# A change to a kernel

A Trainium2 kernel in raw Bass. Each change is traced through the code before it is run; then its result is given, and at the end why.

## The inputs

The reference program's inputs, by name, type and shape:

~~~text
x: float32 [4, 256, 256]
fside_BxSxS_0: float32 [4, 256, 256]
cond_512: float32 [4, 64]
L0_cond_w: float32 [256]
L0_cond_u: float32 [256]
L0_attn_Wq: float32 [2048, 256]
L0_attn_bq: float32 [2048]
L0_attn_Wk: float32 [512, 256]
L0_attn_bk: float32 [512]
L0_attn_Wv: float32 [512, 256]
L0_attn_bv: float32 [512]
L0_attn_Wo: float32 [256, 2048]
L0_attn_bo: float32 [256]
L0_attn_key_weights: float32 [32]
L0_cond2_w: float32 [256]
L0_cond2_u: float32 [256]
L0_ffn_gate_w: float32 [8, 256]
L0_ffn_w_gate: float32 [8, 256, 176]
L0_ffn_w_up: float32 [8, 256, 176]
L0_ffn_w_down: float32 [8, 176, 256]
L0_ffn_shgate_w: float32 [256]
L0_ffn_shw_gate: float32 [256, 352]
L0_ffn_shw_up: float32 [256, 352]
L0_ffn_shw_down: float32 [352, 256]
L1_cond_w: float32 [256]
L1_cond_u: float32 [256]
L1_attn_w1: float32 [320, 256]
L1_attn_b1: float32 [320]
L1_attn_conv_w: float32 [320, 320, 4]
L1_attn_conv_b: float32 [320]
L1_attn_wa: float32 [320, 320]
L1_attn_ba: float32 [320]
L1_attn_wx: float32 [320, 320]
L1_attn_bx: float32 [320]
L1_attn_lam: float32 [320]
L1_attn_w2: float32 [256, 320]
L1_attn_b2: float32 [256]
L1_cond2_w: float32 [256]
L1_cond2_u: float32 [256]
L1_ffn_wg: float32 [256, 8]
L1_ffn_fc1_w: float32 [8, 256, 1024]
L1_ffn_fc1_b: float32 [8, 1024]
L1_ffn_fc2_w: float32 [8, 1024, 256]
L1_ffn_fc2_b: float32 [8, 256]
L2_cond_w: float32 [256]
L2_cond_u: float32 [256]
L2_attn_Wq: float32 [256, 2048]
L2_attn_Wk: float32 [256, 2048]
L2_attn_Wv: float32 [256, 2048]
L2_attn_Wo: float32 [2048, 256]
L2_attn_bo: float32 [256]
L2_cond2_w: float32 [256]
L2_cond2_u: float32 [256]
L2_ffn_weight: float32 [256, 256]
L2_ffn_scale_weight: float32 [256]
L2_ffn_bias: float32 [256]
L3_cond_w: float32 [256]
L3_cond_u: float32 [256]
L3_attn_time_decay: float32 [256]
L3_attn_time_first: float32 [256]
L3_attn_time_mix_k: float32 [1, 1, 256]
L3_attn_time_mix_v: float32 [1, 1, 256]
L3_attn_time_mix_r: float32 [1, 1, 256]
L3_attn_Wk: float32 [256, 256]
L3_attn_Wv: float32 [256, 256]
L3_attn_Wr: float32 [256, 256]
L3_attn_Wo: float32 [256, 256]
L3_cond2_w: float32 [256]
L3_cond2_u: float32 [256]
L3_ffn_gate_w: float32 [8, 256]
L3_ffn_w_gate: float32 [8, 256, 176]
L3_ffn_w_up: float32 [8, 256, 176]
L3_ffn_w_down: float32 [8, 176, 256]
L3_ffn_sw_gate: float32 [256, 704]
L3_ffn_sw_up: float32 [256, 704]
L3_ffn_sw_down: float32 [704, 256]
L3_ffn_shared_gate_w: float32 [256, 1]
~~~

## The kernel

This version passes the check below. Parts that the changes do not touch are left out, as marked.

~~~python
from contextlib import ExitStack
import numpy as np
import concourse.bass as bass
from concourse import mybir
P = 128
NB, T, C = 4, 256, 256
NT = NB * T
CH = C // P
HALF = NT // 2
NL = 8
NP = CH * NB
TOGETHER = ((0,), (1,), (2, 3), (4,), (5, 6, 7))
HD = 64
L0_PAIRS, L0_GROUP = 4, 4
NE, EH = 8, 176
L0_SH, L3_SH = 352, 704
R1, TAPS = 320, 4
FF, CAP = 1024, 256
SLOTS = NE * CAP
L2_PAIRS = 16
F32 = mybir.dt.float32
U32 = mybir.dt.uint32
ALU = mybir.AluOpType
ACT = mybir.ActivationFunctionType
AX_X = mybir.AxisListType.X
# ... lines 26 to 38 left out
class Steps:
    def __init__(self, eng, sem):
        self.eng, self.sem, self.base, self.n = eng, sem, 0, 0
    def mark(self, ins):
        self.n += 1
        return ins.then_inc(self.sem, 1)
    def wait(self):
        self.eng.wait_ge(self.sem, self.base + self.n)
    def link(self, ins):
        self.mark(ins)
        self.wait()
    def enter(self, i, per):
        self.kept = self.base + self.n
        self.base, self.n, self.per = self.kept + i * per, 0, per
    def leave(self, count):
        assert self.n == self.per, (self.n, self.per)
        self.base, self.n = self.kept + count * self.per, 0
def build_program(nc, io, stages=8):
    outer = ExitStack()
    def sem(name):
        return outer.enter_context(nc.semaphore(name))
    def keep(name, shape, dt=F32):
        return outer.enter_context(nc.sbuf_tensor(name, shape, dt))
    xT = keep("xT", [P, CH, NT])
    xin = keep("xin", [P, CH, NT])
# ... lines 64 to 69 left out
    ident = keep("ident", [P, P])
# ... lines 71 to 77 left out
    dve_steps_sem, act_steps_sem, pool_steps_sem = sem("dve_steps"), sem("act_steps"), sem("pool_steps")
    uk_ready = sem("uk_ready")
    euk_ready = sem("euk_ready")
    scans_ready = sem("scans_ready")
    sums_ready = sem("sums_ready")
    sig_ready = sem("sig_ready")
    xin_ready = sem("xin_ready")
    sub_ready = sem("sub_ready")
    exp_ready = sem("exp_ready")
    steps = {"dve": Steps(nc.vector, dve_steps_sem), "act": Steps(nc.scalar, act_steps_sem),
             "pool": Steps(nc.gpsimd, pool_steps_sem)}
    dstep, astep, pstep = steps["dve"], steps["act"], steps["pool"]
    def need(eng, semaphore, count):
        if not isinstance(count, int) or count > 0:
            eng.wait_ge(semaphore, count)
# ... lines 93 to 102 left out
        for kind, src, back in ((0, ekv, ekv_back), (1, ek, ek_back)):
# ... lines 104 to 107 left out
    def piece_act(act, l, i, k):
        act.wait_ge(uk_ready, turn_of(l, i) + 1)
        act.activation(terms[:, k, 1, :], uk[:, k, :], ACT.Exp).then_inc(euk_ready, 1)
    def piece_pool(pool, l, i, k):
        pool.wait_ge(euk_ready, turn_of(l, i) + 1)
        pool.wait_ge(scans_ready, turn_of(l, i) + 1)
        pstep.mark(pool.tensor_tensor(sums[:, k, :, :], scans[:, k, :, 0, :], scans[:, k, :, 1, :], ALU.add))
# ... lines 115 to 117 left out
    def piece_finish(dve, l, i, k):
# ... lines 119 to 122 left out
        dstep.mark(dve.tensor_tensor(part(mod[:, l % 3], i), sums[:, k, 0, :], den, ALU.mult))
# ... lines 124 to 130 left out
    def block_act(act, l):
        for i in range(NP):
            piece_act(act, l, i, i % 2)
    def block_pool(pool, l):
        for i in range(NP):
            piece_pool(pool, l, i, i % 2)
    def condition_act(act, sig):
        act.activation(sig[:, :, :], xT[:, :, :], ACT.Sigmoid).then_inc(sig_ready, 1)
    def condition_dve(dve, l, sig):
        dve.wait_ge(sig_ready, l + 1)
        dstep.wait()
        for b in range(NB):
            c = slice(b * T, (b + 1) * T)
# ... lines 144 to 150 stand in the diff
            crep = st.enter_context(nc.sbuf_tensor("crep", [P, NB, 64], F32))
            small = st.enter_context(nc.sbuf_tensor("small", [P, 8 * NB], F32))
            wexp = st.enter_context(nc.sbuf_tensor("wexp", [P, 2, 2 * NL], F32))
# ... lines 154 to 160 stand in the diff
                sp.dma_start(fside[:, :, :], io["fT"]).then_inc(s_f, 16)
                sp.dma_start(vecs[:, :], io["vecs"]).then_inc(s_vec, 16)
# ... lines 163 to 179 stand in the diff
                block_pool(pool, 0)
            @block.scalar
            def _(act):
                act.wait_ge(s_vec, 16)
                astep.link(act.activation(wexp[:, 0, :], vecs[:, 0:2 * NL], ACT.Exp))
                act.activation(wexp[:, 1, :], wexp[:, 0, :], ACT.Exp, scale=-1.0).then_inc(s_wexp, 1)
                act.wait_ge(s_fmin, 1)
                act.activation(ek[:, :, :], fmin[:, :, :], ACT.Exp).then_inc(s_ek, 1)
# ... lines 188 to 192 left out
                act.wait_ge(s_zero, 1)
                act.activation(ahead(ekv_back), back(ekv), ACT.Identity).then_inc(s_back, 1)
                block_act(act, 0)
            @block.vector
            def _(dve):
# ... lines 198 to 200 left out
                dve.tensor_reduce(small[:, 0:NB], crep[:, :, :], AX_X, ALU.add).then_inc(s_tfsum, 1)
# ... lines 202 to 210 left out
                dve.wait_ge(s_back, 1)
                block_dve(dve, 0)
    stage_first()
    def stage_l0_attn(l):
        NU = L0_GROUP * NB
        NPROJ = 4 + 2 * L0_GROUP
        with ExitStack() as st:
            def sb(name, shape, dt=F32):
                return st.enter_context(nc.sbuf_tensor(name, shape, dt))
# ... lines 220 to 246 left out
            s = {n: sem("A_" + n) for n in names}
# ... lines 248 to 263 left out
            def _(sp):
                def load_kvq(n):
                    need(sp, s["proj_done"], NPROJ * n)
                    sp.dma_start(wkvq[:, :], io["w_l0a"][n][:, 0:1536]).then_inc(s["w_kvq"], 16)
                def load_wo(n):
                    need(sp, s["wo_done"], 4 * n)
                    sp.dma_start(wo[:, :, :].rearrange("p m n -> p (m n)"),
                                 io["w_l0a"][n][:, 1536:2560]).then_inc(s["w_wo"], 16)
                def swap(n, j):
                    src, dst, done = (kraw, kswap, "swap_k") if j == 0 else (qraw, qswap, "swap_q")
# ... lines 274 to 286 left out
                sp.dma_start(rope[:, :, :], io["rope"]).then_inc(s["ld_rope"], 16)
                sp.dma_start(mask[:, :], io["mask"]).then_inc(s["ld_rope"], 16)
# ... lines 289 to 295 left out
            def _(pool):
                def rope_cos(n, j):
                    src = kraw if j == 0 else qraw
                    pool.wait_ge(s["proj_evac"], NPROJ * n + (2 if j == 0 else group(j - 1) + 2))
                    pool.wait_ge(s["rope_done"], 5 * n + j + 1)
                    pool.tensor_tensor(heads(t1[:, :], NB), heads(src[:, :], NB), cosb, ALU.mult).then_inc(s["t1_ready"], 1)
# ... lines 302 to 316 left out
                pool.memset(kz[:, :, :, :], 0.0).then_inc(s["zeroed"], 1)
# ... lines 318 to 326 left out
            def _(act):
                def evac(n, g, out, **k):
                    act.wait_ge(s["proj_done"], NPROJ * n + g + 1)
                    act.activation(out, proj_bank(g)[:, :], ACT.Identity, **k).then_inc(s["proj_evac"], 1)
# ... lines 331 to 342 left out
                def exps(c, u):
                    act.wait_ge(s["max_ready"], NU * c + u + 1)
                    for i in range(4):
                        src, dst = scores(u)[i // 2], prob(u)[i // 2]
# ... lines 347 to 350 left out
                def pt_evac(c, u):
                    act.wait_ge(s["pt_ready"], NU * c + u + 1)
                    act.activation(probT[:, u % 2, 1, :], ps_t[:, 1, 0:384], ACT.Identity).then_inc(s["pt_act"], 1)
# ... lines 354 to 400 left out
            def _(dve):
# ... lines 402 to 410 left out
                def rope_sum(n, j):
                    swapped, done, count = (kswap, "swap_k", n + 1) if j == 0 else (qswap, "swap_q", 4 * n + j)
                    dve.wait_ge(s["rope_done"], 5 * n + j + 1)
                    dve.wait_ge(s[done], 64 * count)
# ... lines 415 to 477 left out
                dve.wait_ge(s["zeroed"], 1)
# ... lines 479 to 486 left out
            def _(pe):
# ... lines 488 to 515 left out
                def turn(c, u):
                    pe.wait_ge(s["norm_done"], NU * c + u + 1)
                    pe.wait_ge(s["pt_dve"], NU * c + u + 1)
                    pe.wait_ge(s["pt_act"], NU * c + u + 1)
                    p1, p0 = prob(u)
                    for r in range(2):
                        pe.transpose(ps_t[:, r, 0:128], p0[:, r, :], ident[:, :])
                        pe.transpose(ps_t[:, r, 128:256], p1[:, r, 0:128], ident[:, :])
                        ins = pe.transpose(ps_t[:, r, 256:384], p1[:, r, 128:256], ident[:, :])
                    ins.then_inc(s["pt_ready"], 1)
# ... lines 526 to 595 left out
    def route_act(act, lt, n):
        act.wait_ge(sub_ready, n)
        act.activation(lt[:, 1, :, :], lt[:, 1, :, :], ACT.Exp).then_inc(exp_ready, 1)
    def route_dve(dve, lt, one, rank, n):
        bc = lambda v: v.unsqueeze(2).to_broadcast([P, 8, NE])
        dstep.link(dve.tensor_reduce(one[:, 2, :], lt[:, 0, :, :], AX_X, ALU.max))
        dve.tensor_tensor(lt[:, 1, :, :], lt[:, 0, :, :], bc(one[:, 2, :]), ALU.subtract).then_inc(sub_ready, 1)
# ... lines 603 to 606 left out
        for k in range(2):
            p, hot = lt[:, 1, :, :], lt[:, 2 + k, :, :]
# ... lines 609 to 617 left out
    moe_sems = {n: sem("moe_" + n) for n in moe_names}
    moe_left = {n: 0 for n in moe_names}
    def stage_moe(l, name):
        NE_CH = EH * NE // P
        NCH = NE_CH + -(-(L0_SH if name == "L0" else L3_SH) // P)
        SLOT = 4
        more = l + 1 < NL
        with ExitStack() as st:
            def sb(n, shape, dt=F32):
                return st.enter_context(nc.sbuf_tensor(name + n, shape, dt))
# ... lines 628 to 632 left out
            lt = sb("lt", [P, 4, 8, NE])
            one = sb("one", [P, 6, 8])
            wide = sig[:, :, :].rearrange("p c (t r) -> p c t r", t=8)
            rowsb = sb("rows", [P, 2, NT])
# ... lines 637 to 643 left out
            def after(eng, n, count):
                if not isinstance(count, int) or count > 0:
                    eng.wait_ge(s[n], moe_left[n] + count)
# ... lines 647 to 671 left out
            later = range(NCH // 2, NP if more else 0)
            @block.sync
            def _(sp):
                sp.dma_start(wgate[:, :, :], io[name + "_gate"]).then_inc(s["ld_gate"], 16)
                sp.dma_start(rank[:, :, :], io["rank"]).then_inc(s["ld_gate"], 16)
                def load_gu(ch, k, n):
                    after(sp, "gu_done", 2 * (ch - SLOT + 1))
                    sp.dma_start(wgu[:, k, :], io[name + "_w"][ch][:, 0:2 * C]).then_inc(s[f"gu{k}"], 16)
                def load_dn(ch, k, n):
                    after(sp, "down_done", ch - SLOT + 1)
                    sp.dma_start(wdn[:, k, :], io[name + "_w"][ch][:, 2 * C:3 * C]).then_inc(s[f"dn{k}"], 16)
# ... lines 683 to 768 left out
            def _(pe):
# ... lines 770 to 775 left out
                ins.then_inc(s["router_done"], 1)
# ... lines 777 to 785 left out
                def rows():
# ... lines 787 to 792 left out
                def down(ch, k, n):
                    after(pe, f"dn{k}", 16 * n + 16)
                    after(pe, "hid_ready", ch + 1)
                    first, last = (isinstance(ch, int) and ch == c for c in (0, NCH - 1))
# ... lines 797 to 812 left out
    def stage_l1_attn(l):
        TP = T + 6
        RC = 3
        rows = (P, P, R1 - 2 * P)
        with ExitStack() as st:
            def sb(n, shape, dt=F32):
                return st.enter_context(nc.sbuf_tensor("R_" + n, shape, dt))
# ... lines 820 to 831 left out
            ps = st.enter_context(nc.psum_tensor("R_ps", [P, 8, HALF], F32))
            names = ("ld_w1 ld_conv ld_gate ld_w2 zeroed done evac lam_ln "
                     "lam_ready a2_ready one_minus root_ready ix_ready scan_ready out_read").split()
            s = {n: sem("R_" + n) for n in names}
# ... lines 836 to 839 left out
            def _(sp):
                sp.dma_start(w1[:, :, :], io["l1_w1"]).then_inc(s["ld_w1"], 16)
                sp.dma_start(wconv[:, :, :], io["l1_conv"]).then_inc(s["ld_conv"], 16)
                sp.dma_start(wgate[:, :, :, :], io["l1_gate"]).then_inc(s["ld_gate"], 16)
                sp.dma_start(w2[:, :, :], io["l1_w2"]).then_inc(s["ld_w2"], 16)
            @block.gpsimd
            def _(pool):
# ... lines 847 to 849 left out
                pool.memset(inp[64:P, 2, :], 0.0).then_inc(s["zeroed"], 1)
# ... lines 851 to 860 left out
            def _(act):
# ... lines 862 to 865 left out
                act.wait_ge(s["zeroed"], 1)
# ... lines 867 to 943 left out
            def _(pe):
                group = [0]
                def product(pairs, n):
# ... lines 947 to 950 left out
                    for i, (w, x) in enumerate(pairs):
                        ins = pe.matmul(ps[0:n, g % 8, :], w, x, start=(i == 0), stop=(i == len(pairs) - 1))
# ... lines 953 to 955 left out
                for h in range(2):
                    for f in range(RC):
                        product([(w1[:, k, f * P:(f + 1) * P], xin[:, k, h512(h)]) for k in range(CH)], P)
                pe.wait_ge(s["ld_conv"], 16)
                for h in range(2):
                    pe.wait_ge(s["evac"], 3 * (h + 1))
                    b = slice(2 * h, 2 * h + 2)
                    for f in range(RC):
                        c = slice(f * P, f * P + rows[f])
                        product([(wconv[:, 2 * k + i, c], hid[:, i, b, 2 * k:2 * k + T]) for k in range(TAPS) for i in range(CH)]
                                + [(wconv[:, 8 + q, c], hid2[:, b, 4 * q:4 * q + T]) for q in range(2)], rows[f])
                pe.wait_ge(s["ld_gate"], 16)
                for h in range(2):
                    pe.wait_ge(s["evac"], G_CONV + 3 * (h + 1))
                    for f in range(RC):
                        c = slice(f * P, f * P + rows[f])
                        for j in range(2):
                            product([(wgate[:, j, k, c], conv[:, k, h512(h)]) for k in range(RC)], rows[f])
# ... lines 974 to 977 left out
                        product([(w2[:, k, m * P:(m + 1) * P], inp[:, k, h512(h)]) for k in range(RC)], P)
    def stage_l1_ffn(l):
        HC = FF // P
        with ExitStack() as st:
            def sb(n, shape, dt=F32):
                return st.enter_context(nc.sbuf_tensor("E_" + n, shape, dt))
            tok = sb("tok", [P, 8, C])
# ... lines 985 to 996 stand in the diff
            rows = sb("rows", [P, 16, C])
            dT = sb("dT", [P, CH, SLOTS])
# ... lines 999 to 1012 stand in the diff
                with eng.Fori(0, NE // 2) as j:
                    body(2 * j, 0, j)
                    body(2 * j + 1, 1, j)
            @block.sync
# ... lines 1017 to 1023 stand in the diff
                    sp.wait_ge(s["fc1_done"], HC // 2 * (e + 1))
                    sp.dma_start(fc1[:, k, :, :].rearrange("p a f -> p (a f)"), io["l1_fc1"][e]).then_inc(s[f"fc1_{k}"], 16)
                    sp.wait_ge(s["fc2_done"], e + 1)
                    sp.dma_start(fc2[:, k, :, :].rearrange("p a f -> p (a f)"), io["l1_fc2"][e]).then_inc(s[f"fc2_{k}"], 16)
                def store(e, k):
                    sp.wait_ge(s["eo_ready"], e + 3)
                    sp.dma_start(eo_dram[ds(e * CAP, CAP), :].rearrange("(a p) d -> p a d", p=P), eo[:, k, :, :]) \
                        .then_inc(s[f"eo_st{k}"], 16)
                for k in range(2):
                    sp.sem_inc(s[f"eo_st{k}"], 16)
                load(0, 0)
                load(1, 1)
                with sp.Fori(1, NE // 2) as j:
                    for k in range(2):
                        load(2 * j + k, k)
                        store(2 * j + k - 2, k)
                for k in range(2):
# ... lines 1041 to 1052 stand in the diff
                        piece_pool(pool, l + 1, 2 * j + k, k)
# ... lines 1054 to 1064 stand in the diff
                condition_act(act, sig)
                route_act(act, lt, 2)
                act.wait_ge(s["x_turned"], 1)
# ... lines 1068 to 1083 stand in the diff
                    for h in range(HC // 2):
                        act.wait_ge(s["fc1_done"], HC // 2 * e + h + 1 + HC)
                        for i in range(2):
                            ins = act.activation(hid[:, k, 2 * h + i, :], ps[:, h, i * CAP:(i + 1) * CAP], ACT.Gelu,
                                                 bias=fc1b[:, k, 2 * h + i:2 * h + i + 1])
                        ins.then_inc(s["gelu_done"], 1)
# ... lines 1090 to 1128 stand in the diff
                def store_rows(e, k, j):
                    piece_scans(dve, l + 1, e, k)
                    dve.wait_ge(s["fc2_done"], e + 3)
                    dve.wait_ge(s[f"eo_st{k}"], 16 * j + 16)
                    dve.tensor_tensor(eo[:, k, :, :], ps[:, 4 + k, :].rearrange("p (a d) -> p a d", a=2),
                                      fc2b[:, ds(e, 1), :].to_broadcast([P, 2, C]), ALU.add).then_inc(s["eo_ready"], 1)
# ... lines 1135 to 1140 stand in the diff
                        store_rows(2 * j + k, k, j)
                        biases(2 * j + k + 2, k)
# ... lines 1143 to 1169 stand in the diff
                        ins = pe.matmul(ps[:, 0, t * NE:(t + 1) * NE], xin[:, k, t * P:(t + 1) * P], wgate[:, k, :],
                                        start=(k == 0), stop=(k == CH - 1))
                ins.then_inc(s["router_done"], 1)
                for t in range(8):
                    for k in range(CH):
# ... lines 1175 to 1198 stand in the diff
                        pe.wait_ge(s["gelu_done"], HC // 2 * e + h + 1)
                        for i in range(2):
                            f = (2 * h + i) * P
                            for c in range(CH):
                                ins = pe.matmul(ps[:, h, i * CAP:(i + 1) * CAP], fc1[:, k, c, f:f + P],
                                                dT[:, c, ds(e * CAP, CAP)], start=(c == 0), stop=(c == CH - 1))
                        ins.then_inc(s["fc1_done"], 1)
                def down(e, k, n):
                    pe.wait_ge(s[f"fc2_{k}"], 16 * n + 16)
                    pe.wait_ge(s["gelu_done"], HC // 2 * (e + 2))
                    pe.wait_ge(s["eo_ready"], e + 1)
                    for a in range(2):
                        for h in range(HC):
# ... lines 1212 to 1218 stand in the diff
                    up(2 * j + 2, 0, j + 1)
                    down(2 * j + 1, 1, j)
# ... lines 1221 to 1231 stand in the diff
        STEPS = PER * ITER
        with ExitStack() as st:
            def sb(n, shape, dt=F32):
                return st.enter_context(nc.sbuf_tensor("K_" + n, shape, dt))
            sig = sb("sig", [P, CH, NT])
            wqkv = sb("wqkv", [P, 2, CH, 3 * P])
            wo = sb("wo", [P, 2, C])
            qT = sb("qT", [P, 2, HALF])
# ... lines 1240 to 1244 left out
            oT = sb("oT", [P, 2, HALF])
            ps_q = st.enter_context(nc.psum_tensor("K_ps_q", [P, HALF], F32))
            ps_kvp = st.enter_context(nc.psum_tensor("K_ps_kvp", [P, 2, 2, 2 * P], F32))
            ps_kv = st.enter_context(nc.psum_tensor("K_ps_kv", [P, HALF], F32))
            ps_o = st.enter_context(nc.psum_tensor("K_ps_o", [P, 2, HALF], F32))
            ps_t = st.enter_context(nc.psum_tensor("K_ps_t", [P, HALF], F32))
            ps_y = st.enter_context(nc.psum_tensor("K_ps_y", [P, HALF], F32))
            names = ("wqkv0 wqkv1 wo0 wo1 zeroed q_done q_evac kvp_done kvp_evac kv_done kv_evac o_done quot_ready "
                     "t_done t_evac y_done y_added").split()
            s = {n: sem("K_" + n) for n in names}
            block = st.enter_context(nc.Block())
            def loop(eng, step, per=0, count=None):
                for j in range(PER):
                    step(j, j, 0)
                if count:
                    assert count.n - loop.start == per, (count.n - loop.start, per)
                with eng.Fori(1, ITER) as i:
                    if count:
                        count.enter(i - 1, per)
# ... lines 1264 to 1268 left out
            def _(sp):
                def load(p, k):
                    need(sp, s["kvp_done"], 4 * (p - 1))
                    sp.dma_start(wqkv[:, k, :, :].rearrange("p a b -> p (a b)"), io["l2_wqkv"][p]).then_inc(s[f"wqkv{k}"], 16)
                    need(sp, s["y_done"], 4 * (p - 1))
                    sp.dma_start(wo[:, k, :], io["l2_wo"][p]).then_inc(s[f"wo{k}"], 16)
# ... lines 1275 to 1280 left out
            def _(pool):
                pstep.mark(pool.memset(kv[:, :, :, :], 0.0))
                pool.memset(vs[:, :, :, :, HD:HS], 1.0).then_inc(s["zeroed"], 1)
# ... lines 1284 to 1289 left out
            def _(act):
                condition_act(act, sig)
                act.wait_ge(s["zeroed"], 1)
                def step(n, j, i):
# ... lines 1294 to 1297 left out
                    for h in range(2):
                        act.wait_ge(s["kvp_done"], 2 * n + h + 1)
                        act.activation(ks[:, j % 2, 2 * h:2 * h + 2, :], ps_kvp[:, h, :, 0:P], ACT.Relu)
                        act.activation(vs[:, j % 2, 2 * h:2 * h + 2, :, 0:HD],
                                       ps_kvp[:, h, :, P:2 * P].rearrange("p a (r d) -> p a r d", r=2),
                                       ACT.Identity).then_inc(s["kvp_evac"], 1)
# ... lines 1304 to 1307 left out
                def turned(n, k):
                    act.wait_ge(s["t_done"], n + 1)
                    need(act, s["y_done"], 2 * (n - 1))
                    act.activation(oT[:, k, :], ps_t[:, :], ACT.Identity).then_inc(s["t_evac"], 1)
# ... lines 1312 to 1314 left out
            def _(dve):
# ... lines 1316 to 1318 left out
                dve.wait_ge(s["zeroed"], 1)
# ... lines 1320 to 1353 left out
            def _(pe):
# ... lines 1355 to 1386 left out
                def turn(n):
                    pe.wait_ge(s["quot_ready"], n + 1)
                    need(pe, s["t_evac"], n)
                    for t in range(4):
                        ins = pe.transpose(ps_t[:, t * P:(t + 1) * P], quot[:, t, :], ident[:, :])
                    ins.then_inc(s["t_done"], 1)
# ... lines 1393 to 1396 left out
                def step(n, j, i):
                    first = isinstance(n, int)
# ... lines 1399 to 1426 left out
    def stage_l2_ffn(l):
        with ExitStack() as st:
# ... lines 1429 to 1431 left out
            ps = st.enter_context(nc.psum_tensor("F_ps", [P, 4, HALF], F32))
            s = {n: sem("F_" + n) for n in ("ld_w", "done", "scaled")}
# ... lines 1434 to 1436 left out
            def _(sp):
                sp.dma_start(w[:, :, :], io["l2_w"]).then_inc(s["ld_w"], 16)
# ... lines 1439 to 1462 left out
    def stage_l3_attn(l):
        LOW = -1.0e38
        with ExitStack() as st:
            def sb(n, shape, dt=F32):
                return st.enter_context(nc.sbuf_tensor("V_" + n, shape, dt))
# ... lines 1468 to 1476 left out
            ps = st.enter_context(nc.psum_tensor("V_ps", [P, 8, HALF], F32))
            names = "ld_w w_exp scaled mixed done evac diff_ready exp_ready prod_ready rwkv_ready".split()
            s = {n: sem("V_" + n) for n in names}
# ... lines 1480 to 1485 left out
            def _(sp):
                sp.dma_start(w[:, :, :, :], io["l3_w"]).then_inc(s["ld_w"], 16)
# ... lines 1488 to 1495 left out
            def _(act):
# ... lines 1497 to 1499 left out
                for j, n in enumerate(("mk", "mv", "mr")):
                    for ch in range(CH):
                        act.activation(mixed[:, j, ch, :], xin[:, ch, :], ACT.Identity, scale=vec(n, ch)).then_inc(s["scaled"], 1)
# ... lines 1503 to 1514 left out
            def _(dve):
# ... lines 1516 to 1531 left out
                for ch in range(CH):
                    decayed, first, kc = rest[:, 6 + ch:7 + ch], vec("first", ch), wave(k[:, ch, :])
# ... lines 1534 to 1537 left out
                    before, after = top[:, ch, :, 0:T], top[:, ch, :, 1:T + 1]
# ... lines 1539 to 1572 left out
            def _(pe):
                pe.wait_ge(s["ld_w"], 16)
                for g in range(16):
# ... lines 1576 to 1582 left out
                    for c in range(CH):
                        src = mixed[:, j, c, half(h)] if j < 3 else r[:, c, half(h)]
                        ins = pe.matmul(ps[:, g % 8, :], w[:, j, c, m * P:(m + 1) * P], src, start=(c == 0), stop=(c == CH - 1))
                    ins.then_inc(s["done"], 1)
    def stage_last():
        with ExitStack() as st:
            stored = sem("stored")
            block = st.enter_context(nc.Block())
            @block.sync
            def _(sp):
                sp.dma_start(io["yT"], xT[:, :, :]).then_inc(stored, 16)
# ... lines 1594 to 1622 left out
def lay_out(i):
# ... lines 1624 to 1644 left out
    out["vecs"] = np.concatenate([pieces[n] for n in VEC], 1)
    inv = (f(1.0) / f(10000.0) ** (np.arange(0, HD, 2, dtype=f) / f(HD))).astype(f)
    ang = np.arange(T, dtype=f)[None, :] * inv[:, None]
    cos, sin = np.cos(ang), np.sin(ang)
    out["rope"] = np.stack([np.concatenate([cos] * 4), np.concatenate([-sin, sin] * 2)], 1).astype(f)
    out["mask"] = np.where(np.arange(T)[None, :] - P > np.arange(P)[:, None], f(NEG), f(0))
    wq = i["L0_attn_Wq"].reshape(4, 2, 4, HD, CH, P).transpose(0, 5, 2, 4, 1, 3).reshape(4, P, 1024)
    wk = i["L0_attn_Wk"].reshape(4, P, CH, P).transpose(0, 3, 2, 1).reshape(4, P, 256)
    wv = i["L0_attn_Wv"].reshape(4, P, CH, P).transpose(0, 3, 2, 1).reshape(4, P, 256)
    wo = i["L0_attn_Wo"].reshape(C, 4, 2, 4, HD).transpose(1, 2, 4, 3, 0).reshape(4, P, 1024)
    out["w_l0a"] = np.concatenate([wk, wv, wq, wo], 2)
    for name, sh in (("L0", ("shw_gate", "shw_up", "shw_down")), ("L3", ("sw_gate", "sw_up", "sw_down"))):
        g = lambda n: i[f"{name}_ffn_{n}"]
        shared = g("shgate_w" if name == "L0" else "shared_gate_w").reshape(C, 1)
        out[name + "_gate"] = features(np.concatenate([g("gate_w").T, shared], 1))
        n = -(-g(sh[0]).shape[1] // P)
        up = []
        for a, b in (("w_gate", sh[0]), ("w_up", sh[1])):
            experts = g(a).reshape(NE, C, EH * NE // P, P // NE).transpose(1, 2, 0, 3).reshape(C, -1, P)
            m = np.concatenate([experts, chunks(g(b), 1, n)], 1)
            up.append(m.reshape(CH, P, -1, P).transpose(2, 1, 0, 3).reshape(-1, P, 2 * P))
        experts = g("w_down").reshape(NE, EH * NE // P, P // NE, C).transpose(1, 0, 2, 3).reshape(-1, P, C)
        down = np.concatenate([experts, chunks(g(sh[2]), 0, n)], 0)
        out[name + "_w"] = np.concatenate(up + [down], 2)
    out["rank"] = np.broadcast_to(np.arange(NE, 0, -1, dtype=f), (P, 8, NE))
    w1 = i["L1_attn_w1"].T
    out["l1_w1"] = features(np.concatenate([w1, w1[:, 2 * P:]], 1))
    cw = i["L1_attn_conv_w"].transpose(2, 1, 0)
    full = cw[:, :2 * P].reshape(TAPS * CH, P, R1)
    half = cw[:, 2 * P:].reshape(2, P, R1)
    out["l1_conv"] = np.concatenate([full, half], 0).transpose(1, 0, 2)
# ... lines 1676 to 1684 stand in the diff
    w = np.stack([i["L2_attn_" + n].reshape(CH, P, L2_PAIRS, P) for n in ("Wq", "Wk", "Wv")], 3)
    out["l2_wqkv"] = w.transpose(2, 1, 0, 3, 4).reshape(L2_PAIRS, P, CH * 3 * P)
    out["l2_wo"] = i["L2_attn_Wo"].reshape(L2_PAIRS, P, C)
    out["l2_w"] = features(i["L2_ffn_weight"].T)
    out["l3_w"] = np.stack([features(i["L3_attn_" + n].T) for n in ("Wk", "Wv", "Wr", "Wo")], 1)
    return {k: np.ascontiguousarray(v) for k, v in out.items()}
def kernel(**inputs):
    import concourse.bacc as bacc
    from concourse.bass_utils import run_bass_kernel_spmd
    arrays = lay_out({k: np.asarray(v) for k, v in inputs.items()})
    nc = bacc.Bacc("TRN2", target_bir_lowering=False, num_devices=1)
    io = {n: nc.dram_tensor(n + "_dram", a.shape, mybir.dt.from_np(a.dtype), kind="ExternalInput").ap()
          for n, a in arrays.items()}
    io["yT"] = nc.dram_tensor("yT_dram", (P, CH, NT), F32, kind="ExternalOutput").ap()
    build_program(nc, io)
    r = run_bass_kernel_spmd(nc, [{n + "_dram": a for n, a in arrays.items()}], core_ids=[0])
    y = r.results[0]["yT_dram"]
    return y.transpose(1, 0, 2).reshape(C, NT).T.reshape(NB, T, C)
~~~

## The check

Each version is built for the chip and then run in the instruction-level simulator with its race detector on. The run must end, and the outputs must be finite and agree with the reference within bounds. A version can fail by a data race, a semaphore race, a deadlock, NaN or inf, wrong values, a read of memory that it has not written, or a refusal by the build. The simulator fills memory that was never written with NaN and refuses most reads of bytes that still belong to an earlier tile.

## Change 1, to the kernel above

~~~diff
--- before.py
+++ after.py
@@ -144,7 +144,7 @@
             ins = dve.scalar_tensor_tensor(out=xin[:, :, c], in0=sig[:, :, c], scalar=gain[:, b:b + 1],
                                            in1=mod[:, l % 3, :, c], op0=ALU.mult, op1=ALU.mult)
         ins.then_inc(xin_ready, 1)
-    disp_dram = nc.dram_tensor("disp_scratch", (SLOTS, C), F32, kind="Internal").ap()
+    tok_dram = nc.dram_tensor("token_scratch", (NT, C), F32, kind="Internal").ap()
     eo_dram = nc.dram_tensor("expert_out_scratch", (SLOTS, C), F32, kind="Internal").ap()
     def stage_first():
         with ExitStack() as st:
@@ -154,7 +154,7 @@
             fmin = st.enter_context(nc.sbuf_tensor("fmin", [P, CH, NT], F32))
             s_vec, s_x, s_f, s_c, s_id = sem("ld_vecs"), sem("ld_x"), sem("ld_f"), sem("ld_cond"), sem("ld_ident")
             s_tfsum, s_tf, s_fmin, s_ek, s_wexp = (sem(n) for n in ("tf_sum", "tf", "f_min", "ek_rdy", "w_exp"))
-            s_zero, s_back, s_blank, s_blanked = sem("zeroed"), sem("reversed"), sem("blank"), sem("slots_blanked")
+            s_zero, s_back = sem("zeroed"), sem("reversed")
             block = st.enter_context(nc.Block())
             @block.sync
             def _(sp):
@@ -163,17 +163,11 @@
                 sp.dma_start(crep[:, :, :], io["cond"]).then_inc(s_c, 16)
                 sp.dma_start(xT[:, :, :], io["xT"]).then_inc(s_x, 16)
                 sp.dma_start(ident[:, :], io["ident"]).then_inc(s_id, 16)
-                sp.wait_ge(s_blank, 1)
-                for i in range(2):
-                    sp.dma_start(disp_dram.rearrange("(i p a) d -> i p (a d)", i=2, p=P)[i],
-                                 xin[:, :, :].rearrange("p c t -> p (c t)")).then_inc(s_blanked, 16)
-                sp.wait_ge(s_blanked, 32)
                 sp.wait_ge(s_x, 16)
                 sp.wait_ge(s_id, 16)
             @block.gpsimd
             def _(pool):
                 pstep.link(pool.memset(scans[:, :, :, :, :], 0.0))
-                pool.memset(xin[:, :, :], 0.0).then_inc(s_blank, 1)
                 pool.wait_ge(s_ek, 1)
                 pool.wait_ge(s_f, 16)
                 pool.tensor_tensor(ekv[:, :, :], ek[:, :, :], fside[:, :, :], ALU.mult).then_inc(s_zero, 1)
@@ -985,12 +979,18 @@
             sig = tok[:, :, :].rearrange("p a b -> p (a b)").rearrange("p (c t) -> p c t", c=CH)
             wgate = sb("wgate", [P, CH, NE])
             rank = sb("rank", [P, 8, NE])
-            base = sb("base", [NE, 4])
+            seq = sb("seq", [P, 4, 8 * 2 * NE])
+            ids = sb("ids", [P, CAP + 16])
             lt = sb("lt", [P, 4, 8, NE])
             one = sb("one", [P, 4, 8])
             gates = sb("gates", [P, 16])
-            slotf = sb("slotf", [P, 3, 16])
-            sloti = sb("sloti", [P, 2, 16], U32)
+            hot = sb("hot", [P, NE * 16])
+            before = sb("before", [P, NE * 16])
+            token = sb("token", [P, 16, NE])
+            part16 = sb("part16", [P, 2, 16, NE])
+            col = sb("col", [P, 6, 16])
+            sloti = sb("sloti", [P, 16], U32)
+            tokeni = sb("tokeni", [P, 16], U32)
             fc1 = sb("fc1", [P, 2, CH, FF])
             fc2 = sb("fc2", [P, 2, HC, C])
             fc2b = sb("fc2b", [P, NE, C])
@@ -999,14 +999,13 @@
             hid = sb("hid", [P, 2, HC, CAP])
             fc1b = sb("fc1b", [P, 2, HC])
             eo = sb("eo", [P, 2, 2, C])
-            flat = rows[:, :, :].rearrange("p a b -> p (a b)")
-            picks, count = flat[0:NE, 0:SLOTS], flat[0:NE, SLOTS:2 * SLOTS]
-            fits, pos = dT[0:NE, 0, :], dT[0:NE, 1, :]
+            same = rows
+            choice = lt[:, 2:4, :, :].rearrange("p k t e -> p (k t) e")
             ps = st.enter_context(nc.psum_tensor("E_ps", [P, 8, HALF], F32))
-            names = ("ld_gate ld_fc2b fc1_0 fc1_1 fc2_0 fc2_1 router_done "
-                     "x_turned tok_ready hot_ready hot_turned picks_ready slots_ready slots_ps sidx_ready scattered "
-                     "rows_loaded rows_turned dT_act dT_dve fc1_done gelu_done fc2_done eo_ready eo_st0 eo_st1 "
-                     "gathered bias_ready y_ready y_turned").split()
+            names = ("ld_gate ld_fc2b fc1_0 fc1_1 fc2_0 fc2_1 router_done x_turned tok_ready tok_stored "
+                     "before_ready count_done same_ready token_done token_ready slot_ready rows0 rows1 rows2 rows3 "
+                     "rows_turned dT_act dT_dve fc1_done gelu_done fc2_done eo_ready eo_st0 eo_st1 bias_ready "
+                     "y_ready y_turned").split()
             s = {n: sem("E_" + n) for n in names}
             block = st.enter_context(nc.Block())
             def experts(eng, body):
@@ -1017,7 +1016,8 @@
             def _(sp):
                 sp.dma_start(wgate[:, :, :], io["l1_wg"]).then_inc(s["ld_gate"], 16)
                 sp.dma_start(rank[:, :, :], io["rank"]).then_inc(s["ld_gate"], 16)
-                sp.dma_start(base[:, :], io["base"]).then_inc(s["ld_gate"], 16)
+                sp.dma_start(seq[:, :, :], io["seq"]).then_inc(s["ld_gate"], 16)
+                sp.dma_start(ids[:, :], io["ids"]).then_inc(s["ld_gate"], 16)
                 sp.dma_start(fc2b[:, :, :].rearrange("p e d -> p (e d)"), io["l1_fc2b"].to_broadcast([P, NE * C])) \
                     .then_inc(s["ld_fc2b"], 16)
                 def load(e, k):
@@ -1041,12 +1041,12 @@
                     store(NE - 2 + k, k)
             @block.gpsimd
             def _(pool):
-                pool.wait_ge(s["tok_ready"], 1)
-                pool.wait_ge(s["sidx_ready"], 1)
+                pool.wait_ge(s["tok_stored"], 16)
+                pool.wait_ge(s["token_ready"], 1)
                 for i in range(16):
-                    pool.indirect_dma_start(out=disp_dram, out_offset=bass.IndirectOffsetOnAxis(ap=sloti[:, 1, i:i + 1], axis=0),
-                                            in_=tok[:, i % 8, :], in_offset=None, bounds_check=SLOTS - 1,
-                                            oob_is_err=False).then_inc(s["scattered"], 16)
+                    pool.indirect_dma_start(out=rows[:, i, :], out_offset=None, in_=tok_dram,
+                                            in_offset=bass.IndirectOffsetOnAxis(ap=tokeni[:, i:i + 1], axis=0),
+                                            bounds_check=NT - 1, oob_is_err=False).then_inc(s[f"rows{i // 4}"], 16)
                 with pool.Fori(0, NE // 2) as j:
                     pstep.enter(j, 2 * PIECE_POOL_STEPS)
                     for k in range(2):
@@ -1054,11 +1054,12 @@
                 pstep.leave(NE // 2)
                 for k in range(2):
                     pool.wait_ge(s[f"eo_st{k}"], 16 * (NE // 2 + 1))
-                for i in range(16):
-                    pool.indirect_dma_start(out=rows[:, i, :], out_offset=None, in_=eo_dram,
-                                            in_offset=bass.IndirectOffsetOnAxis(ap=sloti[:, 0, i:i + 1], axis=0),
-                                            bounds_check=SLOTS - 1, oob_is_err=False).then_inc(s["gathered"], 16)
-                pool.wait_ge(s["gathered"], 16 * 16)
+                pool.wait_ge(s["slot_ready"], 1)
+                for q in range(4):
+                    for i in (2 * q, 2 * q + 1, 8 + 2 * q, 9 + 2 * q):
+                        pool.indirect_dma_start(out=rows[:, i, :], out_offset=None, in_=eo_dram,
+                                                in_offset=bass.IndirectOffsetOnAxis(ap=sloti[:, i:i + 1], axis=0),
+                                                bounds_check=SLOTS - 1, oob_is_err=False).then_inc(s[f"rows{q}"], 16)
             @block.scalar
             def _(act):
                 act.sem_inc(s["gelu_done"], HC // 2)
@@ -1068,16 +1069,11 @@
                 for j in range(4):
                     ins = act.activation(tok[:, 2 * j:2 * j + 2, :].rearrange("p a b -> p (a b)"), ps[:, 4 + j, :], ACT.Identity)
                 ins.then_inc(s["tok_ready"], 1)
-                act.wait_ge(s["hot_turned"], 1)
-                for j in range(4):
-                    ins = act.activation(picks[:, j * HALF:(j + 1) * HALF], ps[0:NE, 4 + j, :], ACT.Identity)
-                ins.then_inc(s["picks_ready"], 1)
-                act.wait_ge(s["scattered"], 16 * 16)
-                act.dma_start(rows[:, :, :], disp_dram.rearrange("(a p) d -> p a d", p=P)).then_inc(s["rows_loaded"], 16)
-                act.wait_ge(s["rows_turned"], 1)
-                for j in range(4):
-                    ins = act.activation(dT[:, 0, j * HALF:(j + 1) * HALF], ps[:, j, :], ACT.Identity)
-                ins.then_inc(s["dT_act"], 1)
+                act.wait_ge(s["tok_ready"], 1)
+                act.dma_start(tok_dram.rearrange("(t p) d -> p t d", p=P), tok[:, :, :]).then_inc(s["tok_stored"], 16)
+                def turned(g):
+                    act.wait_ge(s["rows_turned"], g + 1)
+                    act.activation(dT[:, 0, g * HALF:(g + 1) * HALF], ps[:, 6, :], ACT.Identity).then_inc(s["dT_act"], 1)
                 def gelu(e, k, j):
                     act.wait_ge(s["bias_ready"], e + 1)
                     act.wait_ge(s["fc2_done"], e + 1)
@@ -1090,39 +1086,50 @@
                 def gelu_piece(e, k, j):
                     gelu(e, k, j)
                     piece_act(act, l + 1, e, k)
-                experts(act, gelu_piece)
+                turned(0)
+                turned(1)
+                gelu(0, 0, 0)
+                turned(2)
+                turned(3)
+                piece_act(act, l + 1, 0, 0)
+                gelu_piece(1, 1, 0)
+                with act.Fori(1, NE // 2) as j:
+                    for k in range(2):
+                        gelu_piece(2 * j + k, k, j)
             @block.vector
             def _(dve):
                 dve.sem_inc(s["eo_ready"], 2)
                 condition_dve(dve, l, sig)
                 dve.wait_ge(s["router_done"], 1)
-                dve.wait_ge(s["ld_gate"], 48)
+                dve.wait_ge(s["ld_gate"], 64)
                 dstep.link(dve.tensor_copy(lt[:, 0, :, :], ps[:, 0, 0:8 * NE].rearrange("p (t e) -> p t e", t=8)))
                 route_dve(dve, lt, one, rank[:, :, :], 2)
-                dve.nop().then_inc(s["hot_ready"], 1)
+                dstep.link(dve.tensor_copy(hot[:, :].rearrange("p (e i) -> p i e", e=NE), choice))
+                dve.tensor_tensor_scan(before[:, :], seq[:, 2, :], hot[:, :], 0.0, ALU.mult, ALU.add).then_inc(s["before_ready"], 1)
+                of = lambda v: v.unsqueeze(2).to_broadcast([P, 16, NE])
+                dve.tensor_tensor(token[:, :, :], choice, of(ids[:, CAP:CAP + 16]), ALU.mult)
+                dstep.link(dve.tensor_tensor(part16[:, 0, :, :], choice, seq[:, 3, :].rearrange("p (i e) -> p i e", e=NE), ALU.mult))
+                dstep.mark(dve.tensor_reduce(col[:, 3, :], part16[:, 0, :, :], AX_X, ALU.add))
+                dve.wait_ge(s["count_done"], 1)
+                dstep.link(dve.tensor_tensor(part16[:, 1, :, :], choice, ps[:, 1, 0:16 * NE].rearrange("p (e i) -> p i e", e=NE), ALU.mult))
+                dstep.link(dve.tensor_reduce(col[:, 0, :], part16[:, 1, :, :], AX_X, ALU.add))
+                dstep.link(dve.tensor_scalar(col[:, 1, :], col[:, 0, :], -1.0, None, ALU.add))
+                for i in range(16):
+                    dve.tensor_scalar(same[:, i, :], ids[:, 0:CAP], col[:, 1, i:i + 1], None,
+                                      ALU.is_equal).then_inc(s["same_ready"], 1)
+                dve.wait_ge(s["token_done"], 1)
+                dve.tensor_copy(tokeni[:, :].rearrange("p (e a) -> p a e", a=2),
+                                ps[:, 2, 0:16].rearrange("p (a e) -> p a e", a=2)).then_inc(s["token_ready"], 1)
                 dstep.link(dve.tensor_tensor(one[:, 2, :], one[:, 0, :], one[:, 1, :], ALU.add))
                 dstep.link(dve.tensor_scalar(one[:, 2, :], one[:, 2, :], 1e-9, None, ALU.max))
                 dstep.link(dve.reciprocal(one[:, 2, :], one[:, 2, :]))
                 for k in range(2):
                     dstep.mark(dve.tensor_tensor(gates[:, 8 * k:8 * k + 8], one[:, k, :], one[:, 2, :], ALU.mult))
-                dve.wait_ge(s["picks_ready"], 1)
-                dstep.link(dve.tensor_tensor_scan(count, base[:, 1:2].to_broadcast([NE, SLOTS]), picks, 0.0, ALU.mult, ALU.add))
-                dstep.link(dve.tensor_scalar(fits, count, float(CAP), None, ALU.is_le))
-                dstep.link(dve.scalar_tensor_tensor(out=pos, in0=count, scalar=-1.0, in1=fits, op0=ALU.add, op1=ALU.mult))
-                dstep.link(dve.scalar_tensor_tensor(out=count, in0=pos, scalar=base[:, 0:1], in1=picks, op0=ALU.add, op1=ALU.mult))
-                dve.tensor_tensor(fits, fits, picks, ALU.mult).then_inc(s["slots_ready"], 1)
-                dve.wait_ge(s["slots_ps"], 1)
-                dstep.link(dve.tensor_copy(slotf[:, 0:2, :].rearrange("p a b -> p (a b)"), ps[:, 0, 0:32]))
-                dstep.link(dve.tensor_tensor(gates[:, :], gates[:, :], slotf[:, 1, :], ALU.mult))
-                dstep.link(dve.tensor_scalar(slotf[:, 2, :], slotf[:, 1, :], -2.0 * SLOTS, 2.0 * SLOTS, ALU.mult, ALU.add))
-                dstep.link(dve.tensor_tensor(slotf[:, 2, :], slotf[:, 2, :], slotf[:, 0, :], ALU.add))
-                dve.tensor_copy(sloti[:, 0, :], slotf[:, 0, :])
-                dve.tensor_copy(sloti[:, 1, :], slotf[:, 2, :]).then_inc(s["sidx_ready"], 1)
-                dve.wait_ge(s["rows_turned"], 1)
-                for j in range(4):
-                    ins = dve.tensor_copy(dT[:, 1, j * HALF:(j + 1) * HALF], ps[:, 4 + j, :])
-                ins.then_inc(s["dT_dve"], 1)
-                dve.wait_ge(s["ld_fc2b"], 16)
+                dstep.link(dve.tensor_scalar(col[:, 2, :], col[:, 0, :], float(CAP), None, ALU.is_le))
+                dstep.mark(dve.tensor_tensor(gates[:, :], gates[:, :], col[:, 2, :], ALU.mult))
+                dstep.link(dve.tensor_tensor(col[:, 4, :], col[:, 1, :], col[:, 2, :], ALU.mult))
+                dstep.link(dve.tensor_tensor(col[:, 4, :], col[:, 4, :], col[:, 3, :], ALU.add))
+                dve.tensor_copy(sloti[:, :], col[:, 4, :]).then_inc(s["slot_ready"], 1)
                 def biases(e, k):
                     dve.tensor_scalar(fc1b[:, k, :], vecs[:, ds(HC * e + VEC["fc1b"][0], HC)], 1.0, None, ALU.mult) \
                         .then_inc(s["bias_ready"], 1)
@@ -1135,6 +1142,10 @@
                     piece_finish(dve, l + 1, e, k)
                 for k in range(2):
                     biases(k, k)
+                for g in range(4):
+                    dve.wait_ge(s["rows_turned"], g + 1)
+                    dve.tensor_copy(dT[:, 1, g * HALF:(g + 1) * HALF], ps[:, 7, :]).then_inc(s["dT_dve"], 1)
+                dve.wait_ge(s["ld_fc2b"], 16)
                 with dve.Fori(0, NE // 2 - 1) as j:
                     dstep.enter(j, 2 * PIECE_DVE_STEPS)
                     for k in range(2):
@@ -1143,27 +1154,25 @@
                 dstep.leave(NE // 2 - 1)
                 for k in range(2):
                     store_rows(NE - 2 + k, k, NE // 2 - 1)
-                dve.wait_ge(s["gathered"], 16 * 16)
-                for k in range(2):
-                    for t in range(8):
-                        if k == 0:
-                            ins = dve.tensor_scalar(tok[:, t, :], rows[:, t, :], gates[:, t:t + 1], None, ALU.mult)
-                        else:
-                            ins = dve.scalar_tensor_tensor(out=tok[:, t, :], in0=rows[:, 8 + t, :], scalar=gates[:, 8 + t:9 + t],
-                                                           in1=tok[:, t, :], op0=ALU.mult, op1=ALU.add)
-                    if k == 0:
-                        dstep.link(ins)
-                ins.then_inc(s["y_ready"], 1)
-                dve.wait_ge(s["y_turned"], 1)
-                for ch in range(CH):
-                    for h in range(2):
+                for q in range(4):
+                    dve.wait_ge(s[f"rows{q}"], 128)
+                    for t in (2 * q, 2 * q + 1):
+                        ins = dve.tensor_scalar(tok[:, t, :], rows[:, t, :], gates[:, t:t + 1], None, ALU.mult)
+                    dstep.link(ins)
+                    for t in (2 * q, 2 * q + 1):
+                        ins = dve.scalar_tensor_tensor(out=tok[:, t, :], in0=rows[:, 8 + t, :], scalar=gates[:, 8 + t:9 + t],
+                                                       in1=tok[:, t, :], op0=ALU.mult, op1=ALU.add)
+                    ins.then_inc(s["y_ready"], 1)
+                for h in range(2):
+                    dve.wait_ge(s["y_turned"], 2 * h + 2)
+                    for ch in range(CH):
                         x = xT[:, ch, h * HALF:(h + 1) * HALF]
                         dstep.link(dve.tensor_tensor(x, x, ps[:, 2 * ch + h, :], ALU.add))
             @block.tensor
             def _(pe):
                 pe.sem_inc(s["fc1_done"], HC)
                 pe.sem_inc(s["fc2_done"], 2)
-                pe.wait_ge(s["ld_gate"], 48)
+                pe.wait_ge(s["ld_gate"], 64)
                 pe.wait_ge(xin_ready, l + 1)
                 for t in range(8):
                     for k in range(CH):
@@ -1175,24 +1184,28 @@
                         ins = pe.transpose(ps[:, 4 + t // 2, t % 2 * C + k * P:t % 2 * C + (k + 1) * P],
                                            xin[:, k, t * P:(t + 1) * P], ident[:, :])
                 ins.then_inc(s["x_turned"], 1)
-                pe.wait_ge(s["hot_ready"], 1)
-                pe.wait_ge(s["tok_ready"], 1)
-                for i in range(16):
-                    ins = pe.transpose(ps[0:NE, 4 + i // 4, i % 4 * P:(i % 4 + 1) * P], lt[:, 2 + i // 8, i % 8, :], ident[:, :])
-                ins.then_inc(s["hot_turned"], 1)
-                pe.wait_ge(s["slots_ready"], 1)
-                for a, src in enumerate((count, fits)):
+                pe.wait_ge(s["before_ready"], 1)
+                pe.matmul(ps[:, 1, 0:16 * NE], seq[:, 1, :], before[:, :], start=True, stop=False)
+                pe.matmul(ps[:, 1, 0:16 * NE], seq[:, 0, :], hot[:, :],
+                          start=False, stop=True).then_inc(s["count_done"], 1)
+                for a in range(2):
                     for i in range(16):
-                        ins = pe.matmul(ps[:, 0, 16 * a + i:16 * a + i + 1], src[:, i * P:(i + 1) * P], base[:, 1:2],
-                                        start=True, stop=True)
-                ins.then_inc(s["slots_ps"], 1)
-                pe.wait_ge(s["rows_loaded"], 16)
-                for a in range(16):
-                    for k in range(CH):
-                        ins = pe.transpose(ps[:, 4 * k + a // 4, a % 4 * P:(a % 4 + 1) * P], rows[:, a, k * P:(k + 1) * P], ident[:, :])
-                ins.then_inc(s["rows_turned"], 1)
-                pe.wait_ge(s["dT_act"], 1)
-                pe.wait_ge(s["dT_dve"], 1)
+                        if a == 0:
+                            pe.wait_ge(s["same_ready"], i + 1)
+                        ins = pe.matmul(ps[:, 2, a * NE:(a + 1) * NE], same[:, i, a * P:(a + 1) * P], token[:, i, :],
+                                        start=(i == 0), stop=(i == 15))
+                ins.then_inc(s["token_done"], 1)
+                def turn(g):
+                    pe.wait_ge(s[f"rows{g}"], 64)
+                    if g == 0:
+                        pe.wait_ge(s["tok_ready"], 1)
+                    else:
+                        pe.wait_ge(s["dT_act"], g)
+                        pe.wait_ge(s["dT_dve"], g)
+                    for a in range(4):
+                        for k in range(CH):
+                            ins = pe.transpose(ps[:, 6 + k, a * P:(a + 1) * P], rows[:, 4 * g + a, k * P:(k + 1) * P], ident[:, :])
+                    ins.then_inc(s["rows_turned"], 1)
                 def up(e, k, n):
                     pe.wait_ge(s[f"fc1_{k}"], 16 * n + 16)
                     for h in range(HC // 2):
@@ -1212,7 +1225,15 @@
                             ins = pe.matmul(ps[:, 4 + k, a * C:(a + 1) * C], hid[:, k, h, a * P:(a + 1) * P], fc2[:, k, h, :],
                                             start=(h == 0), stop=(h == HC - 1))
                     ins.then_inc(s["fc2_done"], 1)
+                turn(0)
+                turn(1)
+                pe.wait_ge(s["dT_act"], 1)
+                pe.wait_ge(s["dT_dve"], 1)
                 up(0, 0, 0)
+                turn(2)
+                turn(3)
+                pe.wait_ge(s["dT_act"], 4)
+                pe.wait_ge(s["dT_dve"], 4)
                 with pe.Fori(0, NE // 2 - 1) as j:
                     up(2 * j + 1, 1, j)
                     down(2 * j, 0, j)
@@ -1221,11 +1242,13 @@
                 up(NE - 1, 1, NE // 2 - 1)
                 down(NE - 2, 0, NE // 2 - 1)
                 down(NE - 1, 1, NE // 2 - 1)
-                pe.wait_ge(s["y_ready"], 1)
-                for t in range(8):
-                    for k in range(CH):
-                        ins = pe.transpose(ps[:, 2 * k + t // 4, t % 4 * P:(t % 4 + 1) * P], tok[:, t, k * P:(k + 1) * P], ident[:, :])
-                ins.then_inc(s["y_turned"], 1)
+                for q in range(4):
+                    pe.wait_ge(s["y_ready"], q + 1)
+                    for t in (2 * q, 2 * q + 1):
+                        for k in range(CH):
+                            ins = pe.transpose(ps[:, 2 * k + t // 4, t % 4 * P:(t % 4 + 1) * P], tok[:, t, k * P:(k + 1) * P],
+                                               ident[:, :])
+                    ins.then_inc(s["y_turned"], 1)
     def stage_l2_attn(l):
         PAIRS, PER, HS = L2_PAIRS, 4, HD + 1
         ITER = PAIRS // 2
@@ -1676,9 +1699,13 @@
     out["l1_gate"] = np.stack([features(i["L1_attn_wa"].T), features(i["L1_attn_wx"].T)], 1)
     out["l1_w2"] = features(i["L1_attn_w2"].T)
     out["l1_wg"] = features(i["L1_ffn_wg"])
-    first = np.zeros((NE, 4), f)
-    first[:, 0], first[:, 1] = np.arange(NE) * CAP, 1.0
-    out["base"] = first
+    n16, later = 2 * NT // P, np.arange(P)[:, None] > np.arange(P)[None, :]
+    carry = np.broadcast_to(np.arange(n16) > 0, (NE, n16)).reshape(-1)
+    slots = np.broadcast_to(np.arange(NE) * CAP, (n16, NE)).reshape(-1)
+    out["seq"] = np.stack([np.where(later, f(-1), f(0)), np.ones((P, P), f), np.broadcast_to(carry, (P, P)),
+                           np.broadcast_to(slots, (P, P))], 1).astype(f)
+    tokens_of = np.arange(P)[:, None] + P * (np.arange(n16) % (NT // P))[None, :]
+    out["ids"] = np.concatenate([np.broadcast_to(np.arange(CAP), (P, CAP)), tokens_of], 1).astype(f)
     out["l1_fc1"] = i["L1_ffn_fc1_w"].reshape(NE, CH, P, FF).transpose(0, 2, 1, 3).reshape(NE, P, CH * FF)
     out["l1_fc2"] = i["L1_ffn_fc2_w"].reshape(NE, FF // P, P, C).transpose(0, 2, 1, 3).reshape(NE, P, FF // P * C)
     out["l1_fc2b"] = i["L1_ffn_fc2_b"].reshape(1, NE * C)
~~~

### Trace

1. Hunks in order.
- `disp_dram` becomes `tok_dram` (NT, C).
- stage_first loses `s_blank`, `s_blanked`, the memset of `xin` and the blanking DMAs.
- stage_l1_ffn swaps `base`, `slotf` for `seq`, `ids`, `hot`, `before`, `token`, `part16`, `col`, `tokeni`, and `same = rows`.
- Semaphores are renamed, with `rows0..3` added.
- SP loads `seq` and `ids`, so `ld_gate` reaches 64.
- Pool gathers tokens into `rows`, then expert outputs in four batches.
- ACT stores `tok`, turns four groups, and peels the first expert trip.
- DVE computes slots by a scan and two products, and copies `dT` in four parts.
- PE counts, inverts, turns through banks 6 and 7, and turns y in four parts.
- lay_out builds `seq` and `ids`.

2. Removed blanking. Does anything need zeros in `xin` or in the dispatch scratch? `condition_dve` writes `xin[:, :, c]` for b = 0..3, columns 0..1023, before `xin_ready`. Empty slots now come from `tokeni`, where a PSUM sum with no match is 0, so token 0 is gathered and finite. The waits on `s_blank` and `s_blanked` went with their increments.

3. Constants. `seq` is [128, 4, 128], as np.stack at axis 1 gives. `carry` is indexed e*16+i and is 0 at i=0; `slots` is indexed i*8+e and read as `"p (i e)"`. `ids` is 256+16 = 272 wide. Four DMAs give 64; PE and DVE both wait for 64.

4. Position arithmetic. `hot` sits at e*16+i. The scan is state*carry+hot, so `before` holds the sum over i' ≤ i, restarted for each expert. `seq[:, 1, :]` (ones) sums that over all partitions. `seq[:, 0, :]` is -1 where row k > column p; a matmul computes `lhsT.T @ rhs`, so it subtracts picks of partitions k > p at the same i. The result is the inclusive rank in order (i, p): for i=0, p=0 exactly its own pick, for i=15, p=127 the expert's total. `col[:, 0]` picks the chosen expert's rank, and `col[:, 1]` makes it start at 0.

5. Inverse. `same[:, i, m]` is 1 where m equals that rank; ranks from 256 up match nothing. `token` holds the token number at the chosen expert only. PSUM bank 2, column a*8+e, partition m gets the token of slot e*256+a*128+m. The copy goes to `tokeni[:, e*2+a]`, and `rows[:, i, :]` with i = 2e+a holds slots i*128+p, matching `dT` column g*512+a*128+p for i = 4g+a. Slot 0 lands at i=0, slot 2047 at i=15.

6. PSUM groups. The Trainium skill's PSUM page says a first matmul clears the written bits of its whole bank. Do two groups overlap in bank 2? The loop runs a outside and i inside, so a=0 has stopped at i=15 before a=1 starts; its data stay and only its bits are cleared. Bank 1 holds one group of two matmuls. No interleaving exists.

7. DVE hazards. Chained reads are linked: `hot` before the scan, `part16[:, 0]` before its reduce, `part16[:, 1]`, `col[:, 0]` and `col[:, 1]` before `same`. `token` is unmarked, but PE reads it only after `same_ready` 1, incremented by a later DVE instruction on a FIFO engine. `gates` and `col[:, 3]` are marked, and each following `link` waits on the running count. `choice` is read directly after `route_dve`, whose closing lines are left out; whether that function ends by waiting for the picks cannot be read here. The replaced code read `one` at once and signalled `hot_ready` from a bare nop there, which fits an ending that waits but does not prove it.

8. `same` aliases `rows`. Could a gather overwrite `same` while PE reads it? PE increments `token_done` on the last matmul (a=1, i=15), DVE waits for it before the `tokeni` copy, and Pool waits for `token_ready` 1. The chain orders every gather after every read.

9. Token store. ACT waits on its own `tok_ready` before `dma_start`, and Pool waits for `tok_stored` 16 before gathering. `tok` overlays `sig`: ACT writes it after `x_turned`, which PE gives after `xin_ready`, so DVE has finished with `sig`. The last overwrite of `tok` follows `rows{q}` at 128, downstream of the store.

10. Row semaphores. First use: i//4 puts four gathers of 16 on each, and PE waits for 64, so all four are needed. Second use: four more, waited at 128. Can the second set help meet 64? Pool issues it after `eo_st` reaches 80 on both sides, which needs `down(7)`, after PE passed turn(3). Batch q holds 2q, 2q+1, 8+2q, 9+2q, exactly the rows DVE reads. The dropped final Pool wait is covered by DVE's four waits.

11. Turn banks. turn(0) writes banks 6 and 7 after `tok_ready`, when ACT has read banks 4..7. turn(1..3) wait for `dT_act` and `dT_dve` at g, so neither reader is in the bank. `up(0)` writes banks 0..3: DVE read bank 0 under a link, bank 1 under a link, and bank 2 before `token_ready`. `up(0)` reads `dT` columns 0..255, inside g=0, while columns 512..1023 may still be being written; the bytes are disjoint.

12. Deadlock walk. DVE runs biases 0 and 1, then the four copies.
- PE: turn(0), turn(1) (needs both at 1), up(0). `gelu_done` starts at 4, so the waits for 1..4 pass.
- ACT: turned(0), turned(1), gelu(0) with `bias_ready` 1, `fc2_done` 2 ≥ 1 and `fc1_done` from 9 to 12, the last supplied by up(0).
- PE: turn(2) needs both at 2, met before gelu. turn(3) needs 3: ACT reaches turned(2) after gelu(0), which needs up(0) and `bias_ready` 1.
- DVE then enters its pieces. `piece_act(0)` follows turned(3) and waits for `uk_ready`, whose increment is in unseen lines; DVE's `piece_scans` is reached without anything that ACT does after it but that piece.
- ACT's loop from 1 to 3 covers experts 2..7; with 0 and 1 peeled all eight run. `turn_of` already takes integers in `block_act`.

No cycle shows.

13. y tail. q=0,1 write banks 0 and 2; q=2,3 write banks 1 and 3. DVE at h=0 waits for `y_turned` 2 and reads banks 0 and 2 while PE may write 1 and 3. At h=1 it waits for 4. Each `tensor_scalar` pair is linked before its accumulate, and `y_ready` rides on the last instruction of the batch.

14. Overflowed picks: `col[:, 2]` = 0 zeroes the gate, and the slot becomes e*256, a row that was stored and is finite. Others give e*256+rank, at most 2047, within SLOTS-1.

15. Operands and space. Each DVE product has at most one PSUM input, outputs into SBUF, and starts at partition 0. Pool touches only SBUF and DRAM. New tiles add about 6 KiB per partition; the whole total cannot be formed from the printed lines. The semaphore count stays level: two more in this stage, two fewer in the first.

16. Weighing. No fault was found. The riskiest new access is the gather into `rows` over `same`, closed by `ins.then_inc(s["token_done"], 1)` with the wait before the `tokeni` copy. What remains open is the unseen end of `route_dve` and the unformed space total. The forecast is a pass.

Verdict before the run: it passes the check (chance of passing: 84 in 100).

### Result

The version passed the check.

## Why change 1 passed

A near version deadlocked:

~~~text
DeadlockException: Deadlock detected!
simulate(): machine quiescent with 8 timeline(s) still parked — deadlock:
  Core 0: ACT waits for DVE, DVE waits for PE, PE waits for ACT.
  The program has branches, so an instruction said to be still to come may never run.
  Core 0: ACT is stuck at I-4140 (EventSemaphore, just before kernel.py:1083): E_bias_ready (Sem210) is 0 and must be >= 1. DVE I-4345 (TensorScalarPtr, kernel.py:1137) would add 1, but comes 1 instruction after I-4343, where DVE is stuck; 3 more instructions would add to it.
[cut]
~~~

From that version to this one:

~~~diff
--- before.py
+++ after.py
@@ -1089,7 +1089,8 @@
                 turned(0)
                 turned(1)
-                gelu_piece(0, 0, 0)
+                gelu(0, 0, 0)
                 turned(2)
                 turned(3)
+                piece_act(act, l + 1, 0, 0)
                 gelu_piece(1, 1, 0)
                 with act.Fori(1, NE // 2) as j:
@@ -1130,8 +1131,4 @@
                 dstep.link(dve.tensor_tensor(col[:, 4, :], col[:, 4, :], col[:, 3, :], ALU.add))
                 dve.tensor_copy(sloti[:, :], col[:, 4, :]).then_inc(s["slot_ready"], 1)
-                for g in range(4):
-                    dve.wait_ge(s["rows_turned"], g + 1)
-                    dve.tensor_copy(dT[:, 1, g * HALF:(g + 1) * HALF], ps[:, 7, :]).then_inc(s["dT_dve"], 1)
-                dve.wait_ge(s["ld_fc2b"], 16)
                 def biases(e, k):
                     dve.tensor_scalar(fc1b[:, k, :], vecs[:, ds(HC * e + VEC["fc1b"][0], HC)], 1.0, None, ALU.mult) \
@@ -1146,4 +1143,8 @@
                 for k in range(2):
                     biases(k, k)
+                for g in range(4):
+                    dve.wait_ge(s["rows_turned"], g + 1)
+                    dve.tensor_copy(dT[:, 1, g * HALF:(g + 1) * HALF], ps[:, 7, :]).then_inc(s["dT_dve"], 1)
+                dve.wait_ge(s["ld_fc2b"], 16)
                 with dve.Fori(0, NE // 2 - 1) as j:
                     dstep.enter(j, 2 * PIECE_DVE_STEPS)
~~~

The place most likely to break is the ring between `turned` on ACT, `turn` on PE and the `dT` copies on DVE. `turn(3)` waits for `dT_act` 3, which only `turned(2)` supplies, and ACT reaches `turned(2)` only after `gelu(0, 0, 0)`. That call begins with `act.wait_ge(s["bias_ready"], e + 1)`. In this version DVE runs `biases(k, k)` before its four copies, so the wait is met without any of PE's turns.

The near version put the copies, each behind `dve.wait_ge(s["rows_turned"], g + 1)`, ahead of the biases. Its message shows ACT at `E_bias_ready (Sem210) is 0 and must be >= 1`, while the DVE instruction that would add 1 stands behind I-4343. The message's ring is ACT, DVE, PE, ACT. PE's wait is not printed; likely it is `dT_act` 3 in `turn(3)`, with DVE held at `rows_turned` 4.

The other edit moves `piece_act` past `turned(3)`. It waits for `uk_ready`, likely raised in DVE's unprinted `piece_scans`, which stands after all four copies; left before `turned(2)`, it would likely close a second ring (not run).

The rule comes from the code and the message: each engine runs its own stream in order, so an increment behind a blocked wait never comes.

On a chip. No chip run of this version is shown, and a pass in the simulator leaves that open.

The trace in hindsight. Step 12 decided it: it put the biases before the copies, followed `turn(3)` back to `turned(2)`, and placed `piece_act` after turned(3). Recounted: `fc1_done` starts at 8 and reaches 12, `gelu_done` starts at 4, `eo_st` ends at 80, and semaphores go from 30 to 32 names. Step 7 left the end of `route_dve` open, and step 12 left the lines that raise `uk_ready` open; the pass shows that the checker met no race or deadlock there. It also settles the unformed space total of step 15, since the build accepted it. The trace did not name the order of `biases` and copies as its riskiest point, choosing the alias of `same` instead.

To carry over. When a peeled pipeline start interleaves evacuations on two engines with other work, check that each wait between two evacuations is met by an instruction that its engine issues before any wait depending on the later evacuation.
